# A change to a kernel

A Trainium2 kernel in raw Bass. Each change is traced through the code before it is run; then its result is given, and at the end why.

## The inputs

The reference program's inputs, by name, type and shape:

~~~text
x: float32 [16, 128, 128]
ctx_1024: float32 [16, 128, 128]
L0_xattn_Wq: float32 [128, 128]
L0_xattn_bq: float32 [128]
L0_xattn_Wk: float32 [128, 128]
L0_xattn_bk: float32 [128]
L0_xattn_Wv: float32 [128, 128]
L0_xattn_bv: float32 [128]
L0_xattn_Wo: float32 [128, 128]
L0_xattn_bo: float32 [128]
L0_ffn_Wr: float32 [128, 16]
L0_ffn_Wg: float32 [16, 128, 64]
L0_ffn_Wu: float32 [16, 128, 64]
L0_ffn_Wd: float32 [16, 64, 128]
L0_ffn_Sg: float32 [128, 128]
L0_ffn_Su: float32 [128, 128]
L0_ffn_Sd: float32 [128, 128]
~~~

## The kernel

This version passes the check below. Parts that the changes do not touch are left out, as marked.

~~~python
from contextlib import ExitStack
import numpy as np
import concourse.bass as bass
from concourse import mybir
F32 = mybir.dt.float32
F32R = mybir.dt.float32r
F16 = mybir.dt.float16
BF16 = mybir.dt.bfloat16
ALU = mybir.AluOpType
ACT = mybir.ActivationFunctionType
AX_X = mybir.AxisListType.X
P = 128
H, DH = 16, 8
HG = 4
NHG = H // HG
NB = 2
T = NB * P
E, FE = 16, 64
NCH = E * FE // P + 1
SHARED = NCH - 1
PAIRS = SHARED // 2
# ... lines 22 to 24 left out
SPLIT_SLOPES = 7
SMALL_SLOPES = 4
SROWS = 4 * DH
ZROWS = 96
AROWS = ZROWS + 2
# ... lines 30 to 37 stand in the diff
def constants():
# ... lines 39 to 44 left out
def xattn_moe_kernel(nc, x, ctxT, wqkvoT, bqk, bv, bo, wgT, wuT, wd, wr, c_ident, c_dist, c_select, out):
    NG = x.shape[1] // NB
# ... lines 47 to 52 left out
    with stack:
        def sb(name, shape, dt=F32):
            return stack.enter_context(nc.sbuf_tensor(name, shape, dt))
        def psum(name, shape):
            return stack.enter_context(nc.psum_tensor(name, shape, F32))
        def sem(name):
            return stack.enter_context(nc.semaphore(name))
        x_all = sb("x_all", [P, NG * NB, P])
        x1_all = sb("x1_all", [P, NG * NB, P])
        wT = sb("wT", [P, 4, P])
        bqk_sb = sb("bqk_sb", [P, 2])
        bv_rep, bo_rep = sb("bv_rep", [P, P]), sb("bo_rep", [P, P])
        wg_sb, wu_sb, wd_sb = sb("wg_sb", [P, NCH, P]), sb("wu_sb", [P, NCH, P]), sb("wd_sb", [P, NCH, P])
        wr_sb = sb("wr_sb", [P, E])
        wg_hi, wg_lo = sb("wg_hi", [P, NCH, P], F32R), sb("wg_lo", [P, NCH, P], F32R)
        wu_hi, wu_lo = sb("wu_hi", [P, NCH, P], F32R), sb("wu_lo", [P, NCH, P], F32R)
        wr_hi, wr_lo = sb("wr_hi", [P, E], F32R), sb("wr_lo", [P, E], F32R)
        ident, ident16 = sb("ident", [P, P]), sb("ident16", [P, P], F16)
        dist16 = sb("dist16", [P, P], F16)
        select = sb("select", [ER, SHARED, P])
# ... lines 73 to 78 stand in the diff
        stats1, mv1 = sb("stats1", [P, NB, 6]), sb("mv1", [P, NB, 2])
        ve1, rstd1 = sb("ve1", [P, NB]), sb("rstd1", [P, NB])
        xn, xnT = sb("xn", [P, NB, P]), sb("xnT", [P, T])
        qk_parts = sb("qk_parts", [P, 2, 2, T], F16)
        stacks_sb = sb("stacks_sb", [AROWS, 2, 2, H, T], F16)
        qs, ks = [stacks_sb[:, i, 0] for i in range(2)], [stacks_sb[:, i, 1] for i in range(2)]
        v_aug = sb("v_aug", [P, NB, 2, 4, 32])
        nmax = sb("nmax", [P, NB, H])
        nsplit = sb("nsplit", [P, NB, 2, H], F16)
        nmT = sb("nmT", [2 * H, NB, P], F16)
        probs = sb("probs", [P, NB, H * P])
        pv_sb = sb("pv_sb", [P, 4 * P])
        rden = sb("rden", [P, 4, 4])
# ... lines 92 to 98 stand in the diff
        lsum, lrec = sb("lsum", [P, NB]), sb("lrec", [P, NB])
# ... lines 100 to 106 left out
        crep = sb("crep", [P, NCH - 1, T])
        th, tg = sb("th", [P, 2, T]), sb("tg", [P, 2, T])
        hid = sb("hid", [P, 2, NCH, T])
        zero, ones16 = sb("zero", [P, 1]), sb("ones16", [P, 1])
        carrier, pool_carrier = sb("carrier", [P, 1]), sb("pool_carrier", [P, 2])
        qk_dram = nc.dram_tensor("qk_dram", [2, 5, P, T], F16, kind="Internal").ap()
        cw_dram = nc.dram_tensor("cw_dram", [NG, E, T], F32, kind="Internal").ap()
        ps_s = [psum("ps_s0", [P, 512]), psum("ps_s1", [P, 512])]
        ps_st = [psum("ps_st0", [P, 512]), psum("ps_st1", [P, 512])]
        ps_pv = psum("ps_pv", [P, 512])
# ... lines 117 to 125 stand in the diff
            sem(n) for n in ("s_x", "s_wqkvo", "s_small", "s_ident", "s_dist", "s_wg", "s_wu", "s_wd", "s_x_rest",
                             "s_ctx_rest"))
        s_ctx, s_qd, s_kd, s_stack, s_cwd, s_out = (sem(n) for n in ("s_ctx", "s_qd", "s_kd", "s_stack", "s_cwd", "s_out"))
        s_crep = [sem("s_crep0"), sem("s_crep1")]
        s_nm = [sem("s_nm0"), sem("s_nm1")]
        wd_half, dve_setup, act_setup = sem("wd_half"), sem("dve_setup"), sem("act_setup")
        xT_mm, q_mm, k_mm, v_mm, s_mm, nm_mm, st_mm, pv_mm, pvT_mm, aT_mm, o_mm, x2T_mm, lg_mm, cwT_mm, up_mm, dn_mm = (
            sem(n) for n in ("xT_mm", "q_mm", "k_mm", "v_mm", "s_mm", "nm_mm", "st_mm", "pv_mm", "pvT_mm", "aT_mm", "o_mm",
                             "x2T_mm", "lg_mm", "cwT_mm", "up_mm", "dn_mm"))
        xT_sb, qkhi_sb, nm_sb, exp_sb, pvev_sb, aT_sb, x2hi_sb, lexp_sb, cwT_sb, tanh_sb = (
            sem(n) for n in ("xT_sb", "qkhi_sb", "nm_sb", "exp_sb", "pvev_sb", "aT_sb", "x2hi_sb", "lexp_sb", "cwT_sb",
                             "tanh_sb"))
        st1_sb, mv1_sb, xn_sb, qklo_sb, v_sb, max_sb, nh_sb, ns_sb, rden_sb, attn_sb, x1_sb, st2_sb, mv2_sb, x2n_sb = (
            sem(n) for n in ("st1_sb", "mv1_sb", "xn_sb", "qklo_sb", "v_sb", "max_sb", "nh_sb", "ns_sb", "rden_sb",
                             "attn_sb", "x1_sb", "st2_sb", "mv2_sb", "x2n_sb"))
        x2lo_sb, lmax_sb, lsh_sb, route_sb, cw_sb, tg_sb, hid_sb, y_sb = (
            sem(n) for n in ("x2lo_sb", "lmax_sb", "lsh_sb", "route_sb", "cw_sb", "tg_sb", "hid_sb", "y_sb"))
        ve1_sb, rstd1_sb, xb_sb, ve2_sb, rstd2_sb, hc_sb, ctx_sb = (
            sem(n) for n in ("ve1_sb", "rstd1_sb", "xb_sb", "ve2_sb", "rstd2_sb", "hc_sb", "ctx_sb"))
# ... lines 145 to 155 stand in the diff
            step(NG - 3, NG - 2, NG - 1, None, (NG - 2) % 2)
            step(NG - 2, NG - 1, None, None, (NG - 1) % 2)
        block = stack.enter_context(nc.Block())
        @block.sync
        def _(sp):
# ... lines 161 to 210 left out
            def step(f, a, p, q, abuf):
                if p is not None:
                    stacks(p, 1 - abuf)
                if a is not None and at_start(a): load_more()
                if f is not None:
                    spread_weights(f)
                if f is not None and not at_start(f):
                    store(f - 1)
# ... lines 219 to 223 left out
            sp.dma_start(dist16[:], c_dist).then_inc(s_dist, 16)
            sp.dma_start(bv_rep[:], bass.AP(bv.tensor, 0, [[0, P], [1, P]])).then_inc(s_small, 16)
            sp.dma_start(bo_rep[:], bass.AP(bo.tensor, 0, [[0, P], [1, P]])).then_inc(s_small, 16)
# ... lines 227 to 233 stand in the diff
        @block.tensor
        def _(pe):
            mm = nc.tensor.matmul
            def keep_clock(n, bank=None):
                for _ in range(n):
                    nc.tensor.transpose(ps_up[1][:, 0, 0:P] if bank is None else bank, ident[:], ident[:])
# ... lines 240 to 244 left out
            def project_q(p):
                pe.wait_ge(xT_sb, p + 1)
# ... lines 247 to 272 stand in the diff
                if b == 0 and g == 0:
                    pe.wait_ge(s_stack, 64 * a + 64)
# ... lines 275 to 286 stand in the diff
                if g == 0:
                    mm(bank[:], dist16[:], slope_hi[:, 0:HG, :], start=True, stop=False, skip_group_check=True)
# ... lines 289 to 294 left out
            def shift_T(a, b):
                pe.wait_ge(ns_sb, 2 * a + b + 1)
# ... lines 297 to 333 stand in the diff
                last.then_inc(st_mm, 1)
            def weigh_values(a, b, f=None):
                pe.wait_ge(exp_sb, 2 * NHG * a + NHG * (b + 1))
# ... lines 337 to 341 left out
                if not (at_start(a) and b == 0):
                    pe.wait_ge(attn_sb, 2 * a + b)
# ... lines 344 to 350 stand in the diff
            def values_T(a, b):
                pe.wait_ge(pvev_sb, 2 * a + b + 1)
                for l in range(4):
# ... lines 354 to 359 stand in the diff
                if f is not None and not at_start(f):
                    pe.wait_ge(y_sb, f)
                nc.tensor.transpose(ps_aT, attn[:], ident[:]).then_inc(aT_mm, 1)
# ... lines 363 to 365 left out
            def expert_in_T(f):
                pe.wait_ge(x2n_sb, NB * f + NB)
                for b in range(NB):
                    last = nc.tensor.transpose(ps_x2T[:, b * P:(b + 1) * P], x2n[:, b, :], ident[:])
                last.then_inc(x2T_mm, 1)
            def router(f):
                for b in range(NB):
                    for n, (u, w) in enumerate(((x2_lo, wr_hi), (x2_hi, wr_lo), (x2_hi, wr_hi))):
                        last = mm(ps_lg[:, b * E:(b + 1) * E], u[:, b * P:(b + 1) * P], w[:], start=(n == 0), stop=(n == 2))
                last.then_inc(lg_mm, 1)
# ... lines 376 to 382 left out
            def weights_T_twice(f):
                pe.wait_ge(cw_sb, f + 1)
                for row in (0, 32):
                    for b in range(NB):
                        last = mm(ps_pv[row:row + E, b * P:(b + 1) * P], cw[:, b, :], ident[:], start=True, stop=True,
                                  skip_group_check=True)
                last.then_inc(cwT_mm, 1)
            def up(f, c):
                if c == 0:
# ... lines 392 to 399 stand in the diff
                for k, weights in enumerate(gate_up):
                    for n, w in enumerate(weights):
                        mm(ps_up[c % 2][:, k, :], w[:, c, :], x2_hi[:], start=(k == 0 and n == 0), stop=False,
                           skip_group_check=True)
# ... lines 404 to 408 left out
            def down(f, chunks, buf, out_product=None, weighted_sb=None):
                for c in chunks:
                    if c == 0:
# ... lines 412 to 415 left out
                        if out_product is not None:
                            pe.wait_ge(x1_sb, 2 * out_product + 2)
                    if c == SHARED:
                        pe.wait_ge(hid_sb, NCH * f + NCH)
                    elif weighted_sb is not None:
                        pe.wait_ge(weighted_sb, c + 1)
                    elif c % 2 == 0:
                        pe.wait_ge(hc_sb, PAIRS * f + c // 2 + 1)
                    for b in range(NB):
                        last = mm(ps_dn[:, b * P:(b + 1) * P], hid[:, buf, c, b * P:(b + 1) * P], wd_sb[:, c, :],
                                  start=(c == 0 and b == 0), stop=(c == SHARED), skip_group_check=True)
                    last.then_inc(dn_mm, 1)
            def first():
                scores(0, 0, 0, 0)
                scores(0, 0, 1, 0)
                keep_clock(1)
# ... lines 432 to 438 stand in the diff
                keep_clock(2)
# ... lines 440 to 520 stand in the diff
                scores_T(a, 0, 2, abuf)
# ... lines 522 to 547 left out
            project_q(0)
            keep_clock(5)
# ... lines 550 to 558 stand in the diff
                    last = mm(ps_spread[c], select_r[:, c, :], cwT_r[:], start=True, stop=True, skip_group_check=True)
# ... lines 560 to 592 left out
        def _(act):
# ... lines 594 to 612 left out
            def shift_copy(a, b):
                act.wait_ge(nm_mm, 2 * a + b + 1)
                if not at_start(a):
                    act.wait_ge(s_nm[b], 16 * a)
                fn(nmT[:, b, :], ps_nm, ACT.Copy).then_inc(nm_sb, 1)
            def exponential(a, b, g):
# ... lines 619 to 625 stand in the diff
            def values_copy(a, b):
                act.wait_ge(pv_mm, 2 * a + b + 1)
                if not (at_start(a) and b == 0):
                    act.wait_ge(pvT_mm, 2 * a + b)
                fn(pv_sb[:], ps_pv[:], ACT.Copy).then_inc(pvev_sb, 1)
            def attention_copy(a, b):
                act.wait_ge(aT_mm, 2 * a + b + 1)
# ... lines 633 to 638 stand in the diff
                    act.wait_ge(up_mm, NCH * f)
                fn(x2_hi[:], ps_x2T, ACT.Copy).then_inc(x2hi_sb, 1)
            def router_exp(f):
                act.wait_ge(lsh_sb, f + 1)
                if not at_start(f):
                    act.wait_ge(route_sb, ROUTE * f)
                fn(le[:], lsh[:], ACT.Exp).then_inc(lexp_sb, 1)
# ... lines 646 to 650 left out
            def tanh(f, c):
                act.wait_ge(up_mm, NCH * f + c + 1)
                if not (at_start(f) and c < 2):
                    act.wait_ge(tg_sb, NCH * f + max(c - 1, 0))
                fn(th[:, c % 2, :], ps_up[c % 2][:, 0, :], ACT.Tanh, scale=0.5).then_inc(tanh_sb, 1)
# ... lines 656 to 658 left out
            def first():
                qk_high(1)
                shift_copy(0, 0)
                shift_rows(0, 0, 0)
# ... lines 663 to 693 stand in the diff
                tanh(f, 1)
# ... lines 695 to 700 stand in the diff
                shift_copy(a, 1)
                shift_rows(a, 1, abuf)
                second_half(f, a, q)
            def second_half(f, a, q):
# ... lines 705 to 717 left out
                tanh(f, 7)
                values_copy(a, 1)
# ... lines 720 to 725 stand in the diff
            nc.scalar.preload_act_table(ACT.Exp)
            act.wait_ge(zero_sb, 2)
# ... lines 728 to 747 left out
            fn(wr_hi[:], wr_sb[:], ACT.Copy).then_inc(act_setup, 1)
            act.wait_ge(s_stack, 64)
            act.dma_start(wu_sb[:], wuT).then_inc(s_wu, 16)
# ... lines 751 to 760 stand in the diff
            tanh(f, 1)
# ... lines 762 to 771 left out
        def _(dve):
# ... lines 773 to 800 left out
            def qk_low(p, k):
                if at_start(p):
                    dve.wait_ge(qkhi_sb, 2 - k)
                else:
                    dve.wait_ge(qkhi_sb, 2 * p + 2)
                    if k:
                        dve.wait_ge(s_kd, 32 * p)
                    else:
                        dve.wait_ge(s_qd, 16 * p)
                bank = ps_k0 if k and at_start(p) else ps_qk[:, k * T:(k + 1) * T]
                v.scalar_tensor_tensor(out=qk_parts[:, k, 1, :], in0=bank, scalar=bqk_sb[:, k:k + 1],
                                       in1=qk_parts[:, k, 0, :], op0=ALU.add, op1=ALU.subtract).then_inc(qklo_sb, 1)
            def values(p):
                dve.wait_ge(v_mm, p + 1)
                if at_start(p):
# ... lines 816 to 827 stand in the diff
                v.tensor_reduce(nmax[:, b, HG * g:HG * g + HG], ps_s[g % 2][:].rearrange("p (h j) -> p h j", h=HG), AX_X, ALU.max,
# ... lines 829 to 853 stand in the diff
                v.tensor_tensor(x1_all[:, a * NB + b, :], ps_o, xb[:, b, :], ALU.add).then_inc(x1_sb, 1)
            def norm2_stats(a, b):
                dve.wait_ge(x1_sb, 2 * a + b + 1)
                carry_wait()
                v.bn_stats(stats2[:, b, :], x1_all[:, a * NB + b, :]).then_inc(st2_sb, 1)
# ... lines 859 to 875 stand in the diff
                    dve.wait_ge(up_mm, NCH * f)
                v.tensor_tensor(x2_lo[:], ps_x2T, x2_hi[:].bitcast(F32), ALU.subtract).then_inc(x2lo_sb, 1)
            logits = ps_lg.rearrange("p (b e) -> p b e", b=NB)
            def router_max(f):
                dve.wait_ge(lg_mm, f + 1)
                v.tensor_reduce(lmax[:], logits, AX_X, ALU.max).then_inc(lmax_sb, 1)
            def router_shift(f):
                if not at_start(f):
                    dve.wait_ge(lexp_sb, f)
                dve.wait_ge(lmax_sb, f + 1)
                v.tensor_tensor(lsh[:], logits, lmax[:].unsqueeze(2).to_broadcast([P, NB, E]), ALU.subtract).then_inc(lsh_sb, 1)
# ... lines 887 to 914 left out
            def gate(f, c):
                dve.wait_ge(tanh_sb, NCH * f + c + 1)
                v.scalar_tensor_tensor(out=tg[:, c % 2, :], in0=th[:, c % 2, :], scalar=1.0, in1=ps_up[c % 2][:, 0, :],
                                       op0=ALU.add, op1=ALU.mult).then_inc(tg_sb, 1)
            def hidden(f, c, buf):
                dve.wait_ge(tg_sb, NCH * f + c + 1)
                v.tensor_tensor(hid[:, buf, c, :], tg[:, c % 2, :], ps_up[c % 2][:, 1, :], ALU.mult).then_inc(hid_sb, 1)
            def residual2(f):
# ... lines 923 to 989 stand in the diff
                max_high(a, 0)
# ... lines 991 to 1001 left out
                router_shift(f)
# ... lines 1003 to 1012 stand in the diff
                gate(f, 3)
# ... lines 1014 to 1018 left out
                route(f, 6)
# ... lines 1020 to 1025 stand in the diff
                if not at_start(f): residual2(f - 1)
# ... lines 1027 to 1034 left out
                row_sums(a, 1)
# ... lines 1036 to 1042 stand in the diff
            v.memset(zero[:], 0.0).then_inc(zero_sb, 1)
            v.memset(ones16[:], two_ones).then_inc(zero_sb, 1)
# ... lines 1045 to 1054 left out
            qk_low(0, 0)
# ... lines 1056 to 1065 stand in the diff
                dve.wait_ge(hid_sb, NCH * f + c + 1)
# ... lines 1067 to 1073 stand in the diff
            hidden(f, 0, last)
# ... lines 1075 to 1110 left out
        def _(pool):
# ... lines 1112 to 1120 left out
                g.tensor_tensor(rstd1[:], ve1[:], neg_half[:], ALU.pow).then_inc(rstd1_sb, 1)
# ... lines 1122 to 1131 stand in the diff
                    pool.wait_ge(s_x, 16)
# ... lines 1133 to 1137 left out
            def copy_ctx(p):
                if at_start(p):
                    pool.wait_ge(s_ctx, 16)
                else:
                    if isinstance(p, int) and p == 2:
                        pool.wait_ge(s_ctx, 32)
# ... lines 1144 to 1155 stand in the diff
                pool.wait_ge(hid_sb, NCH * f + 2 * pair + 2)
                h2, c2 = hid[:, buf, 2 * pair:2 * pair + 2, :], crep[:, 2 * pair:2 * pair + 2, :]
                g.tensor_tensor(h2, h2, c2, ALU.mult).then_inc(hc_sb, 1)
            def step(f, a, p, q, abuf):
                if f is not None and not at_start(f):
                    pool.wait_ge(x2n_sb, NB * f + NB)
                    for pair in range(1, PAIRS):
                        weigh_experts(f - 1, pair, abuf)
                if a is not None:
# ... lines 1165 to 1172 stand in the diff
                    inverse_deviation2(a, 0)
# ... lines 1174 to 1177 left out
            g.memset(eps_sb[:], EPS).then_inc(own, 1)
            g.memset(v_aug[:], 1.0).then_inc(own, 1)
# ... lines 1180 to 1187 stand in the diff
            pool.wait_ge(ctx_sb, 1)
            inverse_deviation1(1)
# ... lines 1190 to 1198 stand in the diff
def kernel(x, ctx_1024, L0_xattn_Wq, L0_xattn_bq, L0_xattn_Wk, L0_xattn_bk, L0_xattn_Wv, L0_xattn_bv, L0_xattn_Wo,
# ... lines 1200 to 1232 left out
~~~

## The check

Each version is built for the chip and then run in the instruction-level simulator with its race detector on. The run must end, and the outputs must be finite and agree with the reference within bounds. A version can fail by a data race, a semaphore race, a deadlock, NaN or inf, wrong values, a read of memory that it has not written, or a refusal by the build. The simulator fills memory that was never written with NaN and refuses most reads of bytes that still belong to an earlier tile. The race detector takes semaphore waits and drains, with what follows from them, as order. Queue order serves between TensorE's matmuls and transposes, except in the row-tile case below; on another engine it does not order a compute instruction's write after an earlier compute instruction's read, whatever the distance. It also counts as data races, when nothing orders them, two engines on one PSUM bank and 32-partition quadrant, reads included; two matmuls from different row tiles of one tiling mode into one bank and quadrant; and two Pool instructions in which different Q7 cores both read or both write the same 16 partitions, the cores being counted from each operand's start partition. A wait on an engine's compute instruction covers its earlier compute instructions. Most reads of SBUF or PSUM bytes last written under another tensor's name are refused, padding included.

## Change 1, to the kernel above

~~~diff
--- before.py
+++ after.py
@@ -30,8 +30,6 @@
 ER = 32 + E
 def at_start(i):
     return isinstance(i, int) and i == 0
-def is_second(i):
-    return isinstance(i, int) and i == 1
 def slopes():
     hh = np.arange(1, H + 1, dtype=np.float32)
     return np.exp(-np.power(np.float32(5000.0), (hh - 1) / (H - 1) * np.float32(0.8))).astype(np.float32)
@@ -73,6 +71,7 @@
         slope_hi = sb("slope_hi", [P, SPLIT_SLOPES, P], F16)
         slope_lo = sb("slope_lo", [P, SPLIT_SLOPES, P], F16)
         slope_small = sb("slope_small", [P, SMALL_SLOPES, P], BF16)
+        bias_T = sb("bias_T", [P, 2, HG * P])
         neg_half, eps_sb = sb("neg_half", [P, NB]), sb("eps_sb", [P, NB])
         ctx_all = sb("ctx_all", [P, NG * T])
         ctx_g = sb("ctx_g", [P, T])
@@ -83,7 +82,6 @@
         stacks_sb = sb("stacks_sb", [AROWS, 2, 2, H, T], F16)
         qs, ks = [stacks_sb[:, i, 0] for i in range(2)], [stacks_sb[:, i, 1] for i in range(2)]
         v_aug = sb("v_aug", [P, NB, 2, 4, 32])
-        nmax = sb("nmax", [P, NB, H])
         nsplit = sb("nsplit", [P, NB, 2, H], F16)
         nmT = sb("nmT", [2 * H, NB, P], F16)
         probs = sb("probs", [P, NB, H * P])
@@ -92,7 +90,8 @@
         attn, attnT = sb("attn", [P, P]), sb("attnT", [P, P])
         xb = sb("xb", [P, NB, P])
         stats2, mv2 = sb("stats2", [P, NB, 6]), sb("mv2", [P, NB, 2])
-        ve2, rstd2 = sb("ve2", [P, NB]), sb("rstd2", [P, NB])
+        ve2, rstd2, nmr2 = sb("ve2", [P, NB]), sb("rstd2", [P, NB]), sb("nmr2", [P, NB])
+        minus = sb("minus", [P, NB])
         x2n = sb("x2n", [P, NB, P])
         x2_hi, x2_lo = sb("x2_hi", [P, T], F32R), sb("x2_lo", [P, T], F32R)
         lmax, lsh, le = sb("lmax", [P, NB]), sb("lsh", [P, NB, E]), sb("le", [P, NB, E])
@@ -116,10 +115,12 @@
         ps_pv = psum("ps_pv", [P, 512])
         ps_up = [psum("ps_up0", [P, 2, T]), psum("ps_up1", [P, 2, T])]
         ps_m = psum("ps_m", [P, 512])
+        ps_nmax = ps_pv[:, 3 * P:3 * P + NB * H].rearrange("p (b h) -> p b h", b=NB)
         ps_nm = ps_pv[0:2 * H, T:T + P // 2].bitcast(F16)
-        ps_qk, ps_v, ps_v1, ps_k0 = ps_st[1], ps_s[1][:, 0:T], ps_up[0][:, 0, :], ps_s[0][:, 0:T]
+        ps_qk, ps_v, ps_k0 = ps_st[1], ps_s[1][:, 0:T], ps_s[0][:, 0:T]
         ps_x2T, ps_lg, ps_cwT = ps_st[0][:, 0:T], ps_st[0][:, T:T + NB * E], ps_pv[0:E, 0:T]
         ps_xT = ps_st[0][:, T:2 * T]
+        ps_bias = (ps_up[0][:].rearrange("p k t -> p (k t)"), ps_m[:])
         ps_dn, ps_aT, ps_o = ps_m[:, 0:T], ps_m[:, T:T + P], ps_m[:, T + P:2 * T]
         ps_spread = [bank[:, i * T:(i + 1) * T] for bank in (ps_s[0], ps_s[1], ps_st[1], ps_st[0]) for i in range(2)]
         s_x, s_wqkvo, s_small, s_ident, s_dist, s_wg, s_wu, s_wd, s_x_rest, s_ctx_rest = (
@@ -145,11 +146,13 @@
         own = sem("pool_own")
         s_select, select_sb, cwTlo_sb, spread_mm, hw_sb = (
             sem(n) for n in ("s_select", "select_sb", "cwTlo_sb", "spread_mm", "hw_sb"))
-        lo_sb = sem("lo_sb")
+        bias_mm, bias_sb = sem("bias_mm"), sem("bias_sb")
+        seed0_sb, seed1_sb = sem("seed0_sb"), sem("seed1_sb")
+        nmr2_sb, minus_sb = sem("nmr2_sb"), sem("minus_sb")
         zero_sb, dve_pads, act_pads = sem("zero_sb"), sem("dve_pads"), sem("act_pads")
         ROUTE = 6
-        def run_steps(eng, step, second):
-            second(0, 1, 2, 3, 1)
+        def run_steps(eng, step):
+            step(0, 1, 2, 3, 1)
             with eng.Fori(0, (NG - 4) // 2) as turn:
                 for k in range(1, 3):
                     step(*(turn * 2 + (k + i) for i in range(4)), (k + 1) % 2)
@@ -227,7 +230,7 @@
             stacks(0, 0)
             step(None, 0, 1, 2, 0)
             load_rest()
-            run_steps(sp, step, step)
+            run_steps(sp, step)
             store(NG - 2)
             store(NG - 1)
             sp.wait_ge(s_out, 16 * NG)
@@ -247,26 +250,23 @@
                 if at_start(p):
                     pe.wait_ge(dve_setup, 2)
                     pe.wait_ge(s_wqkvo, 32)
-                mm(ps_qk[:, 0:T], wT[:, 0, :], xnT[:], start=True, stop=True).then_inc(q_mm, 1)
+                mm(ps_qk[:, 0:T], wT[:, 0, :], xnT[:], start=True, stop=True, skip_group_check=True).then_inc(q_mm, 1)
             def project_k(p):
                 if at_start(p):
                     pe.wait_ge(s_ctx, 16)
                     pe.wait_ge(s_wqkvo, 32)
                 elif isinstance(p, int) and p == 2:
                     pe.wait_ge(s_ctx, 32)
-                mm(ps_k0 if at_start(p) else ps_qk[:, T:2 * T], wT[:, 1, :], ctx_all[:, bass.ds(p * T, T)], start=True,
-                   stop=True).then_inc(k_mm, 1)
+                mm(ps_k0 if at_start(p) else ps_qk[:, T:2 * T], wT[:, 1, :], ctx_all[:, bass.ds(p * T, T)],
+                   start=at_start(p), stop=True, skip_group_check=True).then_inc(k_mm, 1)
             def project_v(p):
                 pe.wait_ge(ctx_sb, p + 1)
-                bank = ps_v
-                if is_second(p):
-                    bank = ps_v1
-                elif not at_start(p):
+                if not at_start(p):
                     pe.wait_ge(max_sb, 2 * NHG * p)
                 if isinstance(p, int) and p == 2:
                     pe.wait_ge(s_ctx_rest, 16)
                 for b in range(NB):
-                    last = mm(bank[:, b * P:(b + 1) * P], ctx_g[:, b * P:(b + 1) * P], wT[:, 2, :], start=True, stop=True)
+                    last = mm(ps_v[:, b * P:(b + 1) * P], ctx_g[:, b * P:(b + 1) * P], wT[:, 2, :], start=True, stop=True)
                 last.then_inc(v_mm, 1)
             def scores(a, b, g, buf):
                 bank, n = ps_s[g % 2], 2 * NHG * a + NHG * b + g
@@ -275,12 +275,12 @@
                     if at_start(a):
                         pe.wait_ge(s_dist, 16)
                         pe.wait_ge(act_setup, 1)
-                        pe.wait_ge(own, 7)
+                        pe.wait_ge(own, 6)
                         pe.wait_ge(dve_pads, 1)
                         pe.wait_ge(act_pads, 1)
-                    elif is_second(a):
+                    elif isinstance(a, int) and a == 1:
                         pe.wait_ge(act_pads, 3)
-                elif b == 0 and g == 1 and not is_second(a):
+                elif b == 0 and g == 1:
                     pe.wait_ge(v_sb, a + 1)
                 else:
                     pe.wait_ge(max_sb, n - 1)
@@ -297,37 +297,45 @@
                 if b == 1:
                     pe.wait_ge(nm_sb, 2 * a + 1)
                 nc.tensor.transpose(ps_nm, nsplit[:, b, :, :].rearrange("p s h -> p (s h)"), ident16[:]).then_inc(nm_mm, 1)
-            def scores_T(a, b, g, buf, f=None, p=None):
-                bank = ps_st[g % 2]
+            def bias(bank, g):
+                h0, first, last = HG * g, True, None
+                n_split = min(max(SPLIT_SLOPES - h0, 0), HG)
+                n_small = min(max(SPLIT_SLOPES + SMALL_SLOPES - h0, 0), HG) - n_split
+                if n_split:
+                    for part in (slope_hi, slope_lo):
+                        last = mm(bank[:, 0:n_split * P], dist16[:], part[:, h0:h0 + n_split, :], start=first, stop=False,
+                                  skip_group_check=True)
+                        first = False
+                if n_small:
+                    j = h0 + n_split - SPLIT_SLOPES
+                    last = mm(bank[:, n_split * P:(n_split + n_small) * P], dist16[:], slope_small[:, j:j + n_small, :],
+                              start=first, stop=False, skip_group_check=True)
+                    first = False
+                return first, last
+            def bias_tiles():
+                pe.wait_ge(s_dist, 16)
+                pe.wait_ge(act_setup, 2)
+                for g in range(2):
+                    _, last = bias(ps_bias[g], g)
+                    last.then_inc(bias_mm, 1)
+            def scores_T(a, b, g, buf, f=None):
+                bank, n, seeded = ps_st[(g + 1) % 2], 2 * NHG * a + NHG * b + g, (b, g) in ((0, 0), (1, 0), (1, 1))
                 if f is not None:
                     pe.wait_ge(lsh_sb, f + 1)
-                if p is not None:
-                    pe.wait_ge(qklo_sb, 2 * p + 2)
-                if at_start(a) and b == 0:
-                    if g >= 2:
-                        pe.wait_ge(exp_sb, g - 1)
-                else:
-                    pe.wait_ge(exp_sb, 2 * NHG * a + NHG * b + g - 1)
+                if (b, g) == (0, 0):
+                    pe.wait_ge(seed0_sb, a + 1)
+                elif seeded:
+                    pe.wait_ge(seed1_sb, 2 * a + g + 1)
+                elif not (at_start(a) and b == 0 and g < 2):
+                    pe.wait_ge(exp_sb, n - 1)
                 if g == 0:
                     pe.wait_ge(s_nm[b], 16 * a + 16)
                     if at_start(a):
                         pe.wait_ge(act_setup, 2)
                         pe.wait_ge(act_pads, 2)
-                h0, first = HG * g, True
-                n_split = min(max(SPLIT_SLOPES - h0, 0), HG)
-                n_small = min(max(SPLIT_SLOPES + SMALL_SLOPES - h0, 0), HG) - n_split
-                if n_split:
-                    for part in (slope_hi, slope_lo):
-                        mm(bank[:, 0:n_split * P], dist16[:], part[:, h0:h0 + n_split, :], start=first, stop=False,
-                           skip_group_check=True)
-                        first = False
-                if n_small:
-                    j = h0 + n_split - SPLIT_SLOPES
-                    mm(bank[:, n_split * P:(n_split + n_small) * P], dist16[:], slope_small[:, j:j + n_small, :],
-                       start=first, stop=False, skip_group_check=True)
-                    first = False
-                for h in range(h0, h0 + HG):
-                    o = (h - h0) * P
+                first = False if seeded else bias(bank, g)[0]
+                for h in range(HG * g, HG * g + HG):
+                    o = (h - HG * g) * P
                     last = mm(bank[:, o:o + P], ks[buf][:, h, b * P:(b + 1) * P], qs[buf][:, h, b * P:(b + 1) * P],
                               start=first, stop=True, skip_group_check=True)
                     first = False
@@ -344,7 +352,7 @@
                 for r in range(2):
                     n = (3, 1)[r]
                     for c in range(4):
-                        h = 3 * c if r == 0 else 12 + c
+                        h = 4 * c + 3 * r
                         last = mm(ps_pv[32 * c:32 * c + 32, r * 3 * P:(r * 3 + n) * P], v_aug[:, b, r, c, :],
                                   probs[:, b, h * P:(h + n) * P], start=True, stop=True, skip_group_check=True)
                 last.then_inc(pv_mm, 1)
@@ -354,6 +362,8 @@
                     last = nc.tensor.transpose(ps_pv[:, l * P:(l + 1) * P], pv_sb[:, l * P:(l + 1) * P], ident[:])
                 last.then_inc(pvT_mm, 1)
             def attention_T(a, b, f):
+                if at_start(a) and b == 0:
+                    pe.wait_ge(bias_sb, 2)
                 pe.wait_ge(attn_sb, 2 * a + b + 1)
                 if not (at_start(a) and b == 0):
                     pe.wait_ge(x1_sb, 2 * a + b)
@@ -392,8 +402,7 @@
                     pe.wait_ge(x2hi_sb, f + 1)
                     if at_start(f):
                         pe.wait_ge(act_setup, 5)
-                        pe.wait_ge(lo_sb, 3)
-                        pe.wait_ge(v_sb, 2)
+                        pe.wait_ge(dve_setup, 5)
                 if not (at_start(f) and c < 2):
                     pe.wait_ge(hid_sb, NCH * f + max(c - 1, 0))
                 gate_up = ((wg_hi, wg_lo), (wu_hi, wu_lo))
@@ -432,7 +441,7 @@
                 project_q(1)
                 project_k(1)
                 scores(0, 0, 2, 0)
-                keep_clock(2)
+                keep_clock(3)
                 scores(0, 0, 3, 0)
                 keep_clock(2)
                 scores(0, 1, 0, 0)
@@ -440,81 +449,62 @@
                 shift_T(0, 0)
                 scores(0, 1, 1, 0)
                 keep_clock(3)
-                project_v(1)
                 scores(0, 1, 2, 0)
                 keep_clock(3)
                 scores(0, 1, 3, 0)
-                keep_clock(8)
+                keep_clock(9)
+                shift_T(0, 1)
+                keep_clock(2)
                 scores_T(0, 0, 0, 0)
-                shift_T(0, 1)
-                scores_T(0, 0, 1, 0, p=1)
+                scores_T(0, 0, 1, 0)
                 scores_T(0, 0, 2, 0)
                 scores_T(0, 0, 3, 0)
                 scores_T(0, 1, 0, 0)
+                weigh_values(0, 0)
                 scores_T(0, 1, 1, 0)
-                weigh_values(0, 0)
-                scores(1, 0, 0, 1)
+                values_T(0, 0)
                 scores_T(0, 1, 2, 0)
-                values_T(0, 0)
-                scores(1, 0, 1, 1)
                 scores_T(0, 1, 3, 0)
-                scores(1, 0, 2, 1)
                 attention_T(0, 0, None)
                 weigh_values(0, 1)
                 project_out(0, 0)
-                scores(1, 0, 3, 1)
+                project_v(1)
                 values_T(0, 1)
-                scores(1, 1, 0, 1)
                 attention_T(0, 1, None)
-                scores(1, 1, 1, 1)
                 project_x(2)
                 project_out(0, 1)
-                shift_T(1, 0)
-            def second(f, a, p, q, abuf):
-                project_q(p)
-                project_k(p)
-                scores(a, 1, 2, abuf)
-                expert_in_T(f)
-                scores(a, 1, 3, abuf)
-                up(f, 0)
-                router(f)
-                up(f, 1)
-                shift_T(a, 1)
-                up(f, 2)
-                scores_T(a, 0, 0, abuf, f=f)
-                up(f, 3)
-                scores_T(a, 0, 1, abuf, p=p)
-                second_half(f, a, p, q, abuf)
             def step(f, a, p, q, abuf):
+                def late_down(*chunks):
+                    if not at_start(f): down(f - 1, chunks, abuf, f)
                 scores(a, 0, 0, abuf)
                 scores(a, 0, 1, abuf)
                 if p is not None:
                     project_q(p)
                     project_k(p)
-                down(f - 1, (0,), abuf, f)
+                late_down(0)
                 scores(a, 0, 2, abuf)
-                down(f - 1, (1,), abuf)
+                late_down(1)
                 expert_in_T(f)
                 scores(a, 0, 3, abuf)
                 up(f, 0)
-                down(f - 1, (2,), abuf)
+                late_down(2)
                 scores(a, 1, 0, abuf)
                 up(f, 1)
                 scores(a, 1, 1, abuf)
                 shift_T(a, 0)
                 router(f)
-                down(f - 1, (3,), abuf)
+                late_down(3)
                 scores(a, 1, 2, abuf)
                 up(f, 2)
-                down(f - 1, (4,), abuf)
+                late_down(4)
                 scores(a, 1, 3, abuf)
                 up(f, 3)
-                down(f - 1, (5,), abuf)
-                scores_T(a, 0, 0, abuf, f=f)
-                down(f - 1, (6,), abuf)
+                late_down(5)
+                scores_T(a, 0, 0, abuf)
+                late_down(6)
                 shift_T(a, 1)
-                scores_T(a, 0, 1, abuf, p=p)
-                down(f - 1, (7,), abuf)
+                scores_T(a, 0, 1, abuf, f=f)
+                late_down(7)
                 second_half(f, a, p, q, abuf)
             def second_half(f, a, p, q, abuf):
                 up(f, 4)
@@ -550,9 +540,11 @@
             project_v(0)
             keep_clock(5)
             project_x(1)
-            keep_clock(36)
+            keep_clock(24)
+            bias_tiles()
+            keep_clock(2)
             first()
-            run_steps(pe, step, second)
+            run_steps(pe, step)
             f, last = NG - 1, (NG - 1) % 2
             def spread(*chunks):
                 for c in chunks:
@@ -619,7 +611,13 @@
                 act.wait_ge(st_mm, 2 * NHG * a + NHG * b + g + 1)
                 if g == 0 and not at_start(a):
                     act.wait_ge(pv_mm, 2 * a + b - 1)
-                fn(probs[:, b, g * HG * P:(g + 1) * HG * P], ps_st[g % 2][:], ACT.Exp).then_inc(exp_sb, 1)
+                fn(probs[:, b, g * HG * P:(g + 1) * HG * P], ps_st[(g + 1) % 2][:], ACT.Exp).then_inc(exp_sb, 1)
+            def seed_first(a, p):
+                if p is not None:
+                    act.wait_ge(qklo_sb, 2 * p + 2)
+                if at_start(a):
+                    act.wait_ge(bias_sb, 2)
+                fn(ps_st[1][:], bias_T[:, 0, :], ACT.Copy).then_inc(seed0_sb, 1)
             def shift_rows(a, b, buf):
                 act.wait_ge(nm_sb, 2 * a + b + 1)
                 act.dma_start(qs[buf][ZROWS:AROWS, :, b * P:(b + 1) * P], nmT[:, b, :]).then_inc(s_nm[b], 16)
@@ -633,6 +631,13 @@
                 if not (at_start(a) and b == 0):
                     act.wait_ge(o_mm, 2 * a + b)
                 fn(attnT[:], ps_aT, ACT.Copy).then_inc(aT_sb, 1)
+            def norm2(a, b):
+                act.wait_ge(nmr2_sb, 2 * a + b + 1)
+                act.wait_ge(x1_sb, 2 * a + b + 1)
+                if not at_start(a):
+                    act.wait_ge(x2T_mm, a)
+                fn(x2n[:, b, :], x1_all[:, a * NB + b, :], ACT.Identity, bias=nmr2[:, b:b + 1],
+                   scale=rstd2[:, b:b + 1]).then_inc(x2n_sb, 1)
             def x2_high(f):
                 act.wait_ge(x2T_mm, f + 1)
                 if not at_start(f):
@@ -663,31 +668,20 @@
                 up_weights_high()
                 shift_copy(0, 1)
                 shift_rows(0, 1, 0)
+                seed_first(0, 1)
                 for b in range(NB):
                     for g in range(NHG):
                         exponential(0, b, g)
-                        if (b, g) == (1, 1): values_copy(0, 0)
+                        if (b, g) == (1, 0): values_copy(0, 0)
                 attention_copy(0, 0)
                 values_copy(0, 1)
                 attention_copy(0, 1)
                 x_T(2)
-                shift_copy(1, 0)
-                shift_rows(1, 0, 1)
-            def second(f, a, p, q, abuf):
-                qk_high(p)
-                x2_high(f)
-                tanh(f, 0)
+                norm2(0, 0)
                 act.wait_ge(s_wd, 16)
                 fn(wd_sb[:], wd_sb[:], ACT.Copy, scale=0.5).then_inc(wd_half, 1)
-                tanh(f, 1)
-                shift_copy(a, 1)
-                shift_rows(a, 1, abuf)
-                router_exp(f)
-                tanh(f, 2)
-                exponential(a, 0, 0)
-                tanh(f, 3)
-                second_half(f, a, q)
             def step(f, a, p, q, abuf):
+                norm2(f, 1)
                 if p is not None: qk_high(p)
                 x2_high(f)
                 tanh(f, 0)
@@ -695,6 +689,7 @@
                 shift_copy(a, 0)
                 shift_rows(a, 0, abuf)
                 tanh(f, 2)
+                seed_first(a, p)
                 router_exp(f)
                 tanh(f, 3)
                 exponential(a, 0, 0)
@@ -720,6 +715,7 @@
                 attention_copy(a, 1)
                 if q is not None: x_T(q)
                 tanh(f, 8)
+                norm2(a, 0)
             def fill(tile, column):
                 words = tile.bitcast(F32)
                 fn(words, bass.AP(column, 0, [[1, words.shape[0]]] + [[0, n] for n in words.shape[1:]]), ACT.Copy).then_inc(act_pads, 1)
@@ -751,10 +747,11 @@
             act.wait_ge(dve_pads, 2)
             fill(ks[1][ZROWS:AROWS], ones16)
             first()
-            run_steps(act, step, second)
+            run_steps(act, step)
             f = NG - 1
             act.wait_ge(s_select, 32)
             fn(select_r[:], select[:], ACT.Copy).then_inc(select_sb, 1)
+            norm2(f, 1)
             x2_high(f)
             tanh(f, 0)
             router_exp(f)
@@ -816,38 +813,39 @@
                     dve.wait_ge(s_small, 32)
                 else:
                     dve.wait_ge(pv_mm, 2 * p)
-                for b in range(NB):
-                    for r, (h0, n) in enumerate(((0, 3), (12, 1))):
-                        w = n * DH
-                        src = (ps_v1 if is_second(p) else ps_v)[:, b * P + h0 * DH:b * P + h0 * DH + 4 * w].rearrange("p (c w) -> p c w", c=4)
-                        bias = bv_rep[:, h0 * DH:h0 * DH + 4 * w].rearrange("p (c w) -> p c w", c=4)
-                        last = v.tensor_tensor(v_aug[:, b, r, :, 0:w], src, bias, ALU.add)
+                src = ps_v.rearrange("p (b c w) -> p b c w", b=NB, c=4)
+                for r, (d0, w) in enumerate(((0, 3 * DH), (3 * DH, DH))):
+                    bias = bv_rep[:].rearrange("p (c w) -> p c w", c=4)[:, :, d0:d0 + w].unsqueeze(1).to_broadcast([P, NB, 4, w])
+                    last = v.tensor_tensor(v_aug[:, :, r, :, d0:d0 + w], src[:, :, :, d0:d0 + w], bias, ALU.add)
                 last.then_inc(v_sb, 1)
             def row_max(a, b, g):
                 dve.wait_ge(s_mm, 2 * NHG * a + NHG * b + g + 1)
-                v.tensor_reduce(nmax[:, b, HG * g:HG * g + HG], ps_s[g % 2][:].rearrange("p (h j) -> p h j", h=HG), AX_X, ALU.max,
+                v.tensor_reduce(ps_nmax[:, b, HG * g:HG * g + HG], ps_s[g % 2][:].rearrange("p (h j) -> p h j", h=HG), AX_X, ALU.max,
                                 negate=True).then_inc(max_sb, 1)
             def max_high(a, b):
                 dve.wait_ge(max_sb, 2 * NHG * a + NHG * (b + 1))
-                v.tensor_tensor(nsplit[:, b, 0, :], nmax[:, b, :], zero[:].to_broadcast([P, H]), ALU.add).then_inc(nh_sb, 1)
+                v.tensor_copy(nsplit[:, b, 0, :], ps_nmax[:, b, :]).then_inc(nh_sb, 1)
             def max_low(a, b):
                 dve.wait_ge(nh_sb, 2 * a + b + 1)
-                v.tensor_tensor(nsplit[:, b, 1, :], nmax[:, b, :], nsplit[:, b, 0, :], ALU.subtract).then_inc(ns_sb, 1)
+                v.tensor_tensor(nsplit[:, b, 1, :], ps_nmax[:, b, :], nsplit[:, b, 0, :], ALU.subtract).then_inc(ns_sb, 1)
+            def bias_copy(g):
+                dve.wait_ge(bias_mm, g + 1)
+                v.tensor_copy(bias_T[:, g, :], ps_bias[g]).then_inc(bias_sb, 1)
+            def seed(a, g):
+                dve.wait_ge(exp_sb, 2 * NHG * a + NHG + g - 1)
+                v.tensor_copy(ps_st[(g + 1) % 2][:], bias_T[:, g, :]).then_inc(seed1_sb, 1)
             def row_sums(a, b):
                 dve.wait_ge(pvT_mm, 2 * a + b + 1)
                 row = ps_pv[:].ap[0]
-                v.reciprocal(rden[:], bass.AP(ps_pv, 24, [list(row), [P, 4], [32, 4]])).then_inc(rden_sb, 1)
+                v.reciprocal(rden[:], bass.AP(ps_pv, 4 * DH - 1, [list(row), [P - 3, 4], [32, 4]])).then_inc(rden_sb, 1)
             def normalise(a, b):
                 row = ps_pv[:].ap[0]
                 dve.wait_ge(rden_sb, 2 * a + b + 1)
                 if not (at_start(a) and b == 0):
                     dve.wait_ge(aT_mm, 2 * a + b)
-                v.tensor_tensor(attn[:, 0:96].rearrange("p (c l d) -> p l c d", c=4, l=3),
-                                bass.AP(ps_pv, 0, [list(row), [P + DH, 3], [32, 4], [1, DH]]),
-                                rden[:, 0:3, :].unsqueeze(3).to_broadcast([P, 3, 4, DH]), ALU.mult)
-                v.tensor_tensor(attn[:, 96:128].rearrange("p (c d) -> p c d", c=4),
-                                bass.AP(ps_pv, 3 * P, [list(row), [32, 4], [1, DH]]),
-                                rden[:, 3, :].unsqueeze(2).to_broadcast([P, 4, DH]), ALU.mult).then_inc(attn_sb, 1)
+                v.tensor_tensor(attn[:].rearrange("p (c l d) -> p l c d", c=4, l=4),
+                                bass.AP(ps_pv, 0, [list(row), [P + DH, 4], [32, 4], [1, DH]]),
+                                rden[:].unsqueeze(3).to_broadcast([P, 4, 4, DH]), ALU.mult).then_inc(attn_sb, 1)
             def residual1(a, b):
                 dve.wait_ge(o_mm, 2 * a + b + 1)
                 dve.wait_ge(xb_sb, a + 1)
@@ -859,17 +857,9 @@
             def norm2_mean(a, b):
                 dve.wait_ge(st2_sb, 2 * a + b + 1)
                 if not at_start(a):
-                    dve.wait_ge(ve2_sb, 2 * a + b - 1)
+                    dve.wait_ge(nmr2_sb, 2 * a + b - 1)
                 carry_wait()
                 v.bn_aggr(mv2[:, b, :], stats2[:, b, :]).then_inc(mv2_sb, 1)
-            def norm2(a, b):
-                dve.wait_ge(rstd2_sb, 2 * a + b + 1)
-                dve.wait_ge(mv2_sb, 2 * a + b + 1)
-                if not at_start(a):
-                    dve.wait_ge(x2T_mm, a)
-                v.scalar_tensor_tensor(out=x2n[:, b, :], in0=x1_all[:, a * NB + b, :], scalar=mv2[:, b, 0:1],
-                                       in1=rstd2[:, b:b + 1].to_broadcast([P, P]), op0=ALU.subtract,
-                                       op1=ALU.mult).then_inc(x2n_sb, 1)
             def x2_low(f):
                 dve.wait_ge(x2hi_sb, f + 1)
                 if not at_start(f):
@@ -923,67 +913,46 @@
                 dve.wait_ge(dn_mm, NCH * f + NCH)
                 x1 = x1_all[:, bass.ds(f * NB, NB), :]
                 v.tensor_tensor(x1, ps_dn.rearrange("p (b d) -> p b d", b=NB), x1, ALU.add).then_inc(y_sb, 1)
+            def weights_low():
+                dve.wait_ge(act_setup, 5)
+                v.tensor_tensor(wg_lo[:], wg_sb[:], wg_hi[:].bitcast(F32), ALU.subtract).then_inc(dve_setup, 1)
+                v.tensor_tensor(wu_lo[:], wu_sb[:], wu_hi[:].bitcast(F32), ALU.subtract).then_inc(dve_setup, 1)
+                v.tensor_tensor(wr_lo[:], wr_sb[:], wr_hi[:].bitcast(F32), ALU.subtract).then_inc(dve_setup, 1)
             def first():
                 for g in range(NHG):
                     row_max(0, 0, g)
                 max_high(0, 0)
                 max_low(0, 0)
-                qk_low(1, 1)
-                qk_low(1, 0)
                 for g in range(NHG):
                     row_max(0, 1, g)
                 max_high(0, 1)
                 max_low(0, 1)
-                row_max(1, 0, 0)
+                qk_low(1, 1)
+                qk_low(1, 0)
+                weights_low()
+                seed(0, 0)
+                seed(0, 1)
                 row_sums(0, 0)
                 normalise(0, 0)
-                row_max(1, 0, 1)
                 norm1_stats(2)
                 norm1_mean(2)
-                row_max(1, 0, 2)
                 residual1(0, 0)
-                row_max(1, 0, 3)
                 norm2_stats(0, 0)
-                max_high(1, 0)
+                row_sums(0, 1)
                 norm2_mean(0, 0)
-                max_low(1, 0)
-                row_sums(0, 1)
                 normalise(0, 1)
-                row_max(1, 1, 0)
                 norm1(2)
-                norm2(0, 0)
+                values(1)
                 residual1(0, 1)
                 norm2_stats(0, 1)
                 norm2_mean(0, 1)
-                values(1)
-            def second(f, a, p, q, abuf):
-                row_max(a, 1, 1)
-                norm2(f, 1)
-                row_max(a, 1, 2)
-                x2_low(f)
-                row_max(a, 1, 3)
-                max_high(a, 1)
-                max_low(a, 1)
-                router_max(f)
-                gate(f, 0)
-                router_shift(f)
-                hidden(f, 0, 1 - abuf)
-                qk_low(p, 1)
-                qk_low(p, 0)
-                gate(f, 1)
-                hidden(f, 1, 1 - abuf)
-                route(f, 0)
-                route(f, 1)
-                gate(f, 2)
-                route(f, 2)
-                hidden(f, 2, 1 - abuf)
-                second_half(f, a, p, q, abuf)
             def step(f, a, p, q, abuf):
+                late = not at_start(f)
                 row_max(a, 0, 0)
-                norm2(f, 1)
                 row_max(a, 0, 1)
-                gate(f - 1, 8)
-                hidden(f - 1, 8, abuf)
+                if late:
+                    gate(f - 1, 8)
+                    hidden(f - 1, 8, abuf)
                 x2_low(f)
                 row_max(a, 0, 2)
                 row_max(a, 0, 3)
@@ -1003,10 +972,10 @@
                 gate(f, 2)
                 hidden(f, 2, 1 - abuf)
                 row_max(a, 1, 3)
+                max_high(a, 1)
                 route(f, 0)
-                max_high(a, 1)
+                max_low(a, 1)
                 route(f, 1)
-                max_low(a, 1)
                 route(f, 2)
                 second_half(f, a, p, q, abuf)
             def second_half(f, a, p, q, abuf):
@@ -1020,6 +989,8 @@
                 gate(f, 4)
                 if q is not None: norm1_mean(q)
                 hidden(f, 4, 1 - abuf)
+                seed(a, 0)
+                seed(a, 1)
                 gate(f, 5)
                 if q is not None: norm1(q)
                 hidden(f, 5, 1 - abuf)
@@ -1036,7 +1007,6 @@
                 norm2_mean(a, 0)
                 normalise(a, 1)
                 if p is not None: values(p)
-                norm2(a, 0)
                 residual1(a, 1)
                 norm2_stats(a, 1)
                 norm2_mean(a, 1)
@@ -1056,10 +1026,13 @@
             norm1(1)
             values(0)
             v.memset(stacks_sb[:, 1].bitcast(F32), 0.0).then_inc(dve_pads, 1)
+            bias_copy(0)
+            bias_copy(1)
+            dve.wait_ge(bias_sb, 2)
             v.memset(select[:], 0.0)
             v.memset(cwT_r[:].bitcast(F32), 0.0).then_inc(dve_pads, 1)
             first()
-            run_steps(dve, step, second)
+            run_steps(dve, step)
             f, last = NG - 1, (NG - 1) % 2
             def weigh_chunk(c):
                 dve.wait_ge(spread_mm, c // 2 + 1)
@@ -1067,7 +1040,6 @@
                 v.tensor_tensor(hid[:, last, c, :], hid[:, last, c, :], ps_spread[c], ALU.mult).then_inc(hw_sb, 1)
             gate(f - 1, 8)
             hidden(f - 1, 8, 1 - last)
-            norm2(f, 1)
             x2_low(f)
             gate(f, 0)
             router_max(f)
@@ -1122,10 +1094,14 @@
             def inverse_deviation2(a, b):
                 pool.wait_ge(mv2_sb, 2 * a + b + 1)
                 g.tensor_tensor(ve2[:, b:b + 1], mv2[:, b, 1:2], eps_sb[:, b:b + 1], ALU.add).then_inc(ve2_sb, 1)
+                g.tensor_tensor(minus[:, b:b + 1], zero[:], mv2[:, b, 0:1], ALU.subtract).then_inc(minus_sb, 1)
                 pool.wait_ge(ve2_sb, 2 * a + b + 1)
                 if not at_start(a):
                     pool.wait_ge(x2n_sb, 2 * a + b - 1)
                 g.tensor_tensor(rstd2[:, b:b + 1], ve2[:, b:b + 1], neg_half[:, b:b + 1], ALU.pow).then_inc(rstd2_sb, 1)
+                pool.wait_ge(rstd2_sb, 2 * a + b + 1)
+                pool.wait_ge(minus_sb, 2 * a + b + 1)
+                g.tensor_tensor(nmr2[:, b:b + 1], minus[:, b:b + 1], rstd2[:, b:b + 1], ALU.mult).then_inc(nmr2_sb, 1)
             def add_bo(a):
                 if at_start(a):
                     pool.wait_ge(s_small, 32)
@@ -1144,12 +1120,6 @@
                     pool.wait_ge(v_mm, p)
                 carry_wait(0)
                 g.tensor_copy(ctx_g[:], ctx_all[:, bass.ds(p * T, T)]).then_inc(ctx_sb, 1)
-            def weights_low():
-                pool.wait_ge(act_setup, 4)
-                g.tensor_tensor(wg_lo[:], wg_sb[:], wg_hi[:].bitcast(F32), ALU.subtract).then_inc(lo_sb, 1)
-                g.tensor_tensor(wr_lo[:], wr_sb[:], wr_hi[:].bitcast(F32), ALU.subtract).then_inc(lo_sb, 1)
-                pool.wait_ge(act_setup, 5)
-                g.tensor_tensor(wu_lo[:], wu_sb[:], wu_hi[:].bitcast(F32), ALU.subtract).then_inc(lo_sb, 1)
             def weigh_experts(f, pair, buf):
                 if pair in (0, PAIRS // 2):
                     pool.wait_ge(s_crep[2 * pair // PAIRS], 32 * f + 32)
@@ -1165,8 +1135,6 @@
                     add_bo(a)
                 if p is not None:
                     copy_ctx(p)
-                if a is not None and at_start(a):
-                    weights_low()
                 if q is not None:
                     inverse_deviation1(q)
                 if a is not None:
@@ -1180,8 +1148,7 @@
             g.memset(pr[:, :, E:], -1.0).then_inc(own, 1)
             g.memset(drop8[:], -1.0).then_inc(own, 1)
             pool.wait_ge(own, 5)
-            g.memset(v_aug[:, :, 1, :, DH:3 * DH], 0.0).then_inc(own, 1)
-            pool.wait_ge(own, 6)
+            pool.wait_ge(zero_sb, 1)
             step(None, None, None, 0, 0)
             pool.wait_ge(rstd1_sb, 1)
             copy_ctx(0)
@@ -1190,9 +1157,9 @@
             pool.wait_ge(s_ident, 16)
             pool.wait_ge(rstd1_sb, 2)
             g.tensor_copy(ident16[:], ident[:]).then_inc(own, 1)
-            pool.wait_ge(own, 7)
+            pool.wait_ge(own, 6)
             step(None, 0, 1, 2, 0)
-            run_steps(pool, step, step)
+            run_steps(pool, step)
             pool.wait_ge(x2n_sb, NB * NG)
             for pair in range(1, PAIRS):
                 weigh_experts(NG - 2, pair, (NG - 2) % 2)
~~~

### Trace

1. The hunks, in order.
- `is_second` is removed.
- SBUF: `bias_T` [P,2,512] fp32 (4096 B per partition), `nmr2` and `minus` are added; `nmax` (128 B) is removed.
- PSUM: `ps_nmax` = `ps_pv` columns 384..415, all 128 partitions. `ps_v1` is removed. `ps_bias` = `ps_up[0]` and `ps_m`.
- Semaphores: `lo_sb` is removed; `bias_mm`, `bias_sb`, `seed0_sb`, `seed1_sb`, `nmr2_sb`, `minus_sb` are added. `run_steps` begins with `step(0,1,2,3,1)`.
- PE: q and k share one group in `ps_qk`; `project_v` always uses `ps_v`; there are new `bias`/`bias_tiles`; `scores_T` swaps banks and skips the bias for (0,0),(1,0),(1,1); the heads in `weigh_values` become `4*c+3*r`; first/step are reordered.
- ACT: `seed_first` and `norm2` are added.
- DVE: `values` is reshaped, `row_max`, `max_high` and `max_low` go through PSUM, and `bias_copy`, `seed`, a new `row_sums`/`normalise` and `weights_low` appear.
- Pool: `minus` and `nmr2` are added; `weights_low` and one memset are removed.

2. Does k survive without `start`? `project_q` clears the bits of bank `ps_qk` and sets columns 0..255. `project_k(p)` with `start=at_start(p)` = False finds columns 256..511 clear and overwrites. For p=0, k has its own bank and start=True. The Trainium skill's PSUM page states exactly this overwrite-where-clear rule, so k is right.

3. Do seeded tiles accumulate? `seed_first` copies into `ps_st[1]`, then `scores_T(a,0,0)` uses start=False. q and k set all 512 columns' bits beforehand, and a copy by ACT leaves them set. With p None, the bits come from the previous step's `scores_T`. For (1,0), bank 1 was last filled by group 2 of b=0; for (1,1), bank 0 by group 3, each with a start=True product and then the rest of the columns. Values add to the seed.

4. Are the seeds ordered? `seed(a,0)` waits `exp_sb` 8a+3, so exp of group 2 has read bank 1. `seed(a,1)` waits 8a+4, so group 3's exp has read bank 0. PE waits `seed1_sb` 2a+1 and 2a+2. `seed_first` waits `qklo_sb` 2p+2, the last read of q/k by DVE. For a=0 it waits `bias_sb` 2. These close.

5. Could the first trip deadlock? DVE order: row maxima, `qk_low(1,*)`, `weights_low` (waits `act_setup` 5), `seed(0,0)` (waits `exp_sb` 3). ACT runs `up_weights_high()`, `shift_copy(0,1)`, `seed_first(0,1)` needing `qklo_sb` 4, which DVE posts before `weights_low`. No cycle in the printed lines; the body of `up_weights_high` is left out.

6. `ps_v` for p=1: `project_v(1)` waits `max_sb` 8, all row maxima of a=0. `values(1)` posts `v_sb` 2, and `scores(1,0,1,1)` waits `v_sb` 2 before overwriting `ps_s[1]`. Ordered.

7. Head layout: c owns heads 4c..4c+3. r=0 covers 4c..4c+2 with weights in columns 0..23, r=1 covers 4c+3 with values at 24..31. Sums are read at column 31 (ones) for l=0, then with step P-3: offsets 31, 156, 281, 406. Within the tiles, l=1 starts at 128, so 156 is its column 28; l=2 gives 25; l=3 gives 22. Values occupy 0..23 for r=0, so 28 and 25 are ones; for r=1 they occupy 24..31, so 22 is a one. All hold sums. The old offset-24 form needed no zeros in r=1 to survive. Normalise offsets 0, 136, 272, 408 match.

8. Now the moved `nmax`. `row_max` is a DVE write into bank `ps_pv`, all four quadrants, guarded only by `dve.wait_ge(s_mm, 2 * NHG * a + NHG * b + g + 1)`. Who else uses this bank meanwhile? `ps_nm = ps_pv[0:2 * H, T:T + P // 2]`, quadrant 0. PE writes it in `shift_T`, ACT reads it in `shift_copy`. Columns 256..319 against 384..415 are disjoint in bytes, but the bank and quadrant are shared.

9. Run a=0. PE issues `scores(0,1,0,0)`, whose completion brings `s_mm` to 5, and afterwards `shift_T(0,0)`, which waits `ns_sb` 1. DVE does `max_low(0,0)` (`ns_sb` becomes 1), then `qk_low` no longer stands between, and `row_max(0,1,0)` needs only `s_mm` 5. That was posted by a product issued before `shift_T(0,0)`. So the transpose into `ps_nm` and the DVE write into `ps_nmax[:,0,...]`'s neighbour b=1 are both released by `max_low(0,0)`. Is there a wait from `row_max` on `nm_mm`? None: its body has only the `s_mm` wait. Does `shift_T(0,0)` wait for `max_sb` 5? Its body waits `ns_sb` 1, and `nm_sb` only for b=1. One line between the two PE calls is left out, but a wait there on PE could not make DVE's row maximum follow the transpose; to order it the other way it would have to demand `max_sb` 5, and `scores` calls printed there ask for no such thing.

10. Independently, ACT: `shift_copy(0,0)` waits `nm_mm` 1 and reads `ps_nm`. DVE's `row_max(0,1,1..3)` wait `s_mm` 6..8, posted by PE products. `scores(0,1,1,0)` waits `max_sb` 4 and comes after `shift_T(0,0)` on PE, so the transpose is ordered before `row_max(0,1,1)`; the ACT read is not ordered with `row_max(0,1,0)` or `row_max(0,1,1)`. That is a DVE write against an ACT read in one bank and quadrant. Previously `nmax` sat in SBUF, so DVE did not touch this bank there.

11. The steady step repeats it: `scores(a,1,0)`, `scores(a,1,1)`, `shift_T(a,0)` on PE against `row_max(a,1,0)` and `row_max(a,1,1)` on DVE, with `s_mm` 8a+5 and 8a+6 both posted before the transpose.

12. The rest, briefly. `max_low` takes one PSUM input and one SBUF input, legal. `nmr2` = -mean·rstd, then Identity with bias and scale gives the norm. `minus`/`nmr2` reuse: Pool's `x2n_sb` wait precedes `rstd2`, and `norm2_mean` waits `nmr2_sb`. Rewriting `minus` follows `mv2_sb` 2a+b+1, which itself follows `nmr2_sb`. The printed lines show no refusal and no unwritten read; the SBUF total cannot be formed.

13. Weighing: steps 9 and 10 give unordered accesses of two engines to bank `ps_pv`, quadrant 0, already in `first()`, on every schedule as far as ordering goes. The bytes do not overlap, so values would likely be right; the failure expected is the detector's bank conflict between `row_max(0,1,·)` and `shift_T(0,0)` or `shift_copy(0,0)`.

Verdict before the run: it fails with a data race (chance of passing: 4 in 100).

### Result

The version failed with a data race.

~~~text
PsumBankConflict: PSUM bank conflict (core 0): PE WRITE(ps_pv) and the earlier DVE WRITE(ps_pv) both use PSUM bank 4, partitions 0-31, and nothing orders them: the earlier instruction is DVE instruction #35 and engine PE is only synchronized with DVE instructions through #34.
Prior Instruction I-2915 : DVE TensorReduce wait:S[s_mm]>=5 out=[dt.float32@ps_pv_set+400:[[512, 128], [1, 4]]] in=[dt.float32@ps_s0_set:[[512, 128], [128, 4], [1, 128]]] op=AluOpType.max axis=AxisListType.X negate=True  update:S[max_sb]++1
Current Instruction I-425 :  PE Matmult wait:S[ns_sb]>=1 out=[dt.float16@ps_pv_set+512:[[1024, 32], [1, 128]]] in=[dt.float16@ident16_set:[[128, 128], [1, 128]], dt.float16@nsplit_set:[[64, 128], [1, 32]]] start_tensor_calc=True stop_tensor_calc=True is_transpose=True tile_size=(128, 32) tile_position=(0, 0)  update:S[nm_mm]++1
~~~

## Trying a fix

Step 9 found it: the message's TensorReduce (`s_mm` >= 5, `ps_pv` column 400) is `row_max(0,1,0)`, the Matmult at column 256 (bytes 1024..1279) is `shift_T(0,0)`. The maxima need a place outside `ps_pv`; SBUF frees every such pair without new waits.

~~~diff
--- before.py
+++ after.py
@@ -83,4 +83,5 @@
         qs, ks = [stacks_sb[:, i, 0] for i in range(2)], [stacks_sb[:, i, 1] for i in range(2)]
         v_aug = sb("v_aug", [P, NB, 2, 4, 32])
+        nmax = sb("nmax", [P, NB, H])
         nsplit = sb("nsplit", [P, NB, 2, H], F16)
         nmT = sb("nmT", [2 * H, NB, P], F16)
@@ -116,5 +117,4 @@
         ps_up = [psum("ps_up0", [P, 2, T]), psum("ps_up1", [P, 2, T])]
         ps_m = psum("ps_m", [P, 512])
-        ps_nmax = ps_pv[:, 3 * P:3 * P + NB * H].rearrange("p (b h) -> p b h", b=NB)
         ps_nm = ps_pv[0:2 * H, T:T + P // 2].bitcast(F16)
         ps_qk, ps_v, ps_k0 = ps_st[1], ps_s[1][:, 0:T], ps_s[0][:, 0:T]
@@ -821,12 +821,12 @@
             def row_max(a, b, g):
                 dve.wait_ge(s_mm, 2 * NHG * a + NHG * b + g + 1)
-                v.tensor_reduce(ps_nmax[:, b, HG * g:HG * g + HG], ps_s[g % 2][:].rearrange("p (h j) -> p h j", h=HG), AX_X, ALU.max,
+                v.tensor_reduce(nmax[:, b, HG * g:HG * g + HG], ps_s[g % 2][:].rearrange("p (h j) -> p h j", h=HG), AX_X, ALU.max,
                                 negate=True).then_inc(max_sb, 1)
             def max_high(a, b):
                 dve.wait_ge(max_sb, 2 * NHG * a + NHG * (b + 1))
-                v.tensor_copy(nsplit[:, b, 0, :], ps_nmax[:, b, :]).then_inc(nh_sb, 1)
+                v.tensor_copy(nsplit[:, b, 0, :], nmax[:, b, :]).then_inc(nh_sb, 1)
             def max_low(a, b):
                 dve.wait_ge(nh_sb, 2 * a + b + 1)
-                v.tensor_tensor(nsplit[:, b, 1, :], ps_nmax[:, b, :], nsplit[:, b, 0, :], ALU.subtract).then_inc(ns_sb, 1)
+                v.tensor_tensor(nsplit[:, b, 1, :], nmax[:, b, :], nsplit[:, b, 0, :], ALU.subtract).then_inc(ns_sb, 1)
             def bias_copy(g):
                 dve.wait_ge(bias_mm, g + 1)
~~~

With `nmax` in SBUF, neither the row maxima nor `max_high` and `max_low` touch `ps_pv`, so the pairs with `shift_T` and `shift_copy` vanish. Rewriting `nmax` for the next group stays behind `ns_sb`, through `shift_T` and `s_mm`. The cost is 128 bytes per partition, whose total cannot be formed. The main risk is a second fault behind the first, such as group 3's exponential, now reading `ps_st[0]`, against `ps_xT` in the partly left-out second half. Chance of passing: 77 in 100.

The patched version passed the check.

The run confirms that `nmax` in SBUF passes the check; the 128 bytes fit, and the forecast's risk over `ps_xT` did not show. The patched version was not run on a chip. The patch cures the fault without adding a wait: the DVE write leaves bank `ps_pv`. It gives up only the PSUM place of the row maxima. The steady step uses the same functions, so it needs no further edit.

## Why change 1 failed

The deciding rule is in the check's statement and in the Trainium skill's PSUM page: two engines on one bank and 32-partition quadrant must be ordered, even on disjoint columns. Before the change `nmax` lay in SBUF, so the row maxima touched only `ps_s` in PSUM and needed no order against `shift_T` or `shift_copy`.

A run of the failing version on the chip could go wrong if the two accesses overlap in time: the PSUM page gives status 1004 and mostly dropped VectorE writes. Not run.

The trace in hindsight. The verdict before the run was right, and steps 8 and 9 decided it. Step 13 is false for the chip in "The bytes do not overlap, so values would likely be right": the PSUM page measured mostly dropped VectorE writes in collisions at disjoint columns too. Step 9 is false in "One line between the two PE calls is left out": the listing prints it, `keep_clock(2)`, whose transposes wait for nothing, so the step's conclusion stands. Step 11 is not settled by the printed lines: PE's steady step prints everything between `scores(a, 1, 1, abuf)` and `shift_T(a, 0)`, but where DVE's `max_low(a, 0)` stands against `row_max(a, 1, 0)` and `row_max(a, 1, 1)` is in lines left out, and a row maximum before `max_low(a, 0)` would be ordered before the transpose. The ACT read of step 10 and the steady repeat were not reached by the failing run; the patched version has neither conflict, as `nmax` is in SBUF. Step 5 rests on the unprinted `up_weights_high`; the patched version, which keeps this order, ended without deadlock.

To carry over. When a small buffer moves from SBUF into spare columns of a PSUM bank, list every other engine's access to that bank and 32-partition quadrant and show that semaphore waits or drains, directly or through other instructions, order each pair, since disjoint columns do not help.
